# A change to a kernel

A Trainium2 kernel in raw Bass. Each change is traced through the code before it is run; then its result is given, and at the end why.

## The inputs

From the reference program:

~~~python
kernel_name = 'mk_conv_preact_d4_conv_nchw64_r2_c9aec5'
~~~

The reference program's inputs, by name, type and shape:

~~~text
x: float32 [4, 32, 96, 96]
L0_conv_w_qkv: float32 [96, 32]
L0_conv_rel_h: float32 [1, 14, 1, 4]
L0_conv_rel_w: float32 [1, 1, 14, 4]
L1_conv_W_ih: float32 [512, 32]
L1_conv_W_hh: float32 [512, 128]
L1_conv_b_ih: float32 [512]
L1_conv_b_hh: float32 [512]
L1_conv_W_lin: float32 [32, 128]
L1_conv_b_lin: float32 [32]
L2_conv_p_w: float32 [18, 32, 3, 3]
L2_conv_p_b: float32 [18]
L2_conv_m_w: float32 [9, 32, 3, 3]
L2_conv_m_b: float32 [9]
L2_conv_conv_w: float32 [32, 32, 3, 3]
L3_conv_M: float32 [8, 8]
~~~

## The kernel

This version passes the check below. Parts that the changes do not touch are left out, as marked.

~~~python
import itertools
from contextlib import ExitStack
import concourse.bass as bass
from concourse import mybir
F32 = mybir.dt.float32
BF16 = mybir.dt.bfloat16
I32 = mybir.dt.int32
U32 = mybir.dt.uint32
ALU = mybir.AluOpType
ACT = mybir.ActivationFunctionType
AX = mybir.AxisListType
P = 128
B, C, H, W = 4, 32, 96, 96
J = 4
R = H // J
HALO = 3
XR = R + 2 * HALO
GN_EPS = 1e-5
BLOCK = 8
WIN = BLOCK + 2 * HALO
HEADS = 4
D = C // HEADS
NB = 6
KEYS = WIN * WIN
HKEYS = KEYS // 2
HWIN = WIN // 2
QS = BLOCK * BLOCK
SCOLS = NB * BLOCK + 2 * HALO
NTERM = 6
ROWS = NTERM * 2 * D
NT = R // BLOCK
NG = 2 * NT
NU = NG * J
KR = 4
SLOTS = 3
PSLOTS = 4
K_TERMS = (slice(0, 3), slice(3, 5), slice(5, 6))
STORES = 6
HID = 128
CHUNKS = ((0, 8), (8, 24), (24, 48), (48, 96))
CHUNK = max(b - a for a, b in CHUNKS)
LIN = 8
GATE_OF = (1, 2, 0, 3)
BOTH_GATE_OF = (2, 0, 1, 3)
WARM = 4
HIST = 16
NTAP = 9
PADW = W + 2
NOFF = 2 * NTAP
NOUT = NOFF + NTAP
BLK = 32
NCOL = W // BLK
TROWS = R + 2
TABLE = TROWS * PADW * J
MROWS = 8
CH = MROWS * NCOL
OFFSET_ROWS = ((4, 8, 8, 4), (8, 8, 8), (8, 8, 8), (8, 8, 8))
CHUNK_OF = [(p, sum(rows[:m]), rows[m]) for p, rows in enumerate(OFFSET_ROWS) for m in range(len(rows))]
CHUNKS_UPTO = [sum(len(rows) for rows in OFFSET_ROWS[:p]) for p in range(B + 1)]
UNITS = R * NCOL
UNIT_AT = [(n, u) for n, (_, _, rows) in enumerate(CHUNK_OF) for u in range(rows * NCOL)]
GUNITS = NCOL
NGRP = UNITS // GUNITS
GN = GUNITS * BLK
ADDS = 2
NADD = NGRP // ADDS
SLOTS2 = 4
RING = 6
TURNS = [(r, r + 1) for r in range(1, R + 2, 2)] + [(0,)]
# ... lines 70 to 75 left out
FIRST = 4
# ... lines 77 to 107 left out
def due_parts():
    stages = [(6 + 3 * NU + W + prep_points(0), 0)]
    for p in range(1, B):
        stages += [(6 + 3 * NU, ATTENDED[p]), (W, STEPPED[p]), (prep_points(p), PREPARED[p])]
    stages += [(NT + 1, SHARED[0]), (NT + 1, SHARED[1]), (REST[0], SHARED[1] + REST[0]), (NT + 1, SHARED[2]),
               (REST[1] - FLUSH, B * UNITS), (FLUSH, B * UNITS)]
# ... lines 114 to 120 left out
def convolution_points(due):
    convolve_at, add_at = [], []
    for k in range(B * NGRP):
        at = first_point(due, GUNITS * (k + 1)) + 2
        if k % ADDS == 0 and k:
            at = max(at, add_at[-1] + 1)
        convolve_at.append(at)
        if k % ADDS == ADDS - 1:
            add_at.append(at + 2)
# ... lines 130 to 140 left out
def network(nc, x_in, l0, l1, l2, l3, out):
# ... lines 142 to 145 left out
    tables = [nc.dram_tensor(f"sample_table{p}", [TABLE, 4 * C], F32, kind="Internal").ap() for p in range(B)]
    k_parts = nc.dram_tensor("k_parts", [2, P, NTERM, NB * KEYS], BF16, kind="Internal").ap()
    q_parts = nc.dram_tensor("q_parts", [2, P, NTERM, NB * 2 * QS], BF16, kind="Internal").ap()
    x_parts = nc.dram_tensor("x_parts", [P, 3, W, R], BF16, kind="Internal").ap()
    ctx = ExitStack()
    with ctx:
        def sb(name, shape, dt=F32, where=ctx):
            return where.enter_context(nc.sbuf_tensor(name, shape, dt))
        def sem(name):
            return ctx.enter_context(nc.semaphore(name))
        x = sb("x", [P, B, XR, W])
# ... lines 157 to 167 left out
        blin = sb("blin", [P, 1])
        wout = sb("wout", [P, NTAP, J * C])
# ... lines 170 to 181 left out
        conv_stats = sb("conv_stats", [P, B, 6 * NADD])
        index = sb("index", [P, SLOTS2, CH, NTAP], I32)
        weight = sb("weight", [P, SLOTS2, CH, NTAP, 4])
        got = sb("got", [P, RING, NTAP, 4 * C])
        red = sb("red", [P, NTAP, 2 * C])
        samp = sb("samp", [P, NTAP, C])
        turned = sb("turned", [P, 2, NTAP, GN])
        scratch = weight[:, :, :, :, :].rearrange("p m u n q -> p (m u n q)")
# ... lines 190 to 195 left out
        with ExitStack() as a0:
# ... lines 197 to 204 left out
            v = sb("v", [HKEYS, 2, NB * 2, J, HEADS, D + 1], where=a0)
            pt = sb("pt", [HKEYS, PSLOTS, 2, 2, 2 * QS], where=a0)
# ... lines 207 to 210 left out
        with ExitStack() as a1:
            xs = sb("xs", [P, J, W, R], BF16, where=a1)
            xn = sb("xn", [P, CHUNK, R], where=a1)
            part = sb("part", [P, 3, CHUNK, R], BF16, where=a1)
# ... lines 215 to 218 left out
            hist = sb("hist", [HID, HIST, W], where=a1)
            ones = sb("ones", [96, 2 * W], BF16, where=a1)
            whh = sb("whh", [HID, 4 * HID], where=a1)
            wlin = sb("wlin", [HID, C], where=a1)
        with ExitStack() as a2:
            near = sb("near", [P, TROWS + 1, PADW + 1], where=a2)
            tab = sb("tab", [PADW, TROWS, J, 4 * C], where=a2)
            base = sb("base", [P, UNITS, NOFF], where=a2)
            cw = sb("cw", [P, NTAP, J * BLK], where=a2)
            ot = sb("ot", [P, CH * BLK], where=a2)
            raw = sb("raw", [P, CH, BLK], where=a2)
            pos = sb("pos", [P, CH, NOFF], where=a2)
            posi = sb("posi", [P, CH, NOFF], I32, where=a2)
            flo = sb("flo", [P, CH, NOFF], where=a2)
            gt = sb("gt", [P, CH, NOFF], where=a2)
            frac = sb("frac", [P, CH, NOFF], where=a2)
            rest = sb("rest", [P, CH, NOFF], where=a2)
            mask = sb("mask", [P, CH, NTAP], where=a2)
            mx0 = sb("mx0", [P, CH, NTAP], where=a2)
            mx1 = sb("mx1", [P, CH, NTAP], where=a2)
        with ExitStack() as a3:
            xr = sb("xr", [P, 2, NPAIR, P], where=a3)
            xt = sb("xt", [P, 2, NPAIR, P], where=a3)
        bank0 = ctx.enter_context(nc.psum_tensor("bank0", [P, 512], F32))
        gates_all = ctx.enter_context(nc.psum_tensor("gates", [P, 2048], F32))
        last = [ctx.enter_context(nc.psum_tensor(f"bank{i}", [P, 512], F32)) for i in range(5, 8)]
        bank = [bank0[:, :]] + [gates_all[:, 512 * i:512 * (i + 1)] for i in range(4)] + [b[:, :] for b in last]
# ... lines 246 to 251 stand in the diff
        misc_ps = bank[7]
        last_ps = (bank[7], bank[1])
        gate = [bank[1 + n][:, 0:2 * W] for n in range(4)]
        warm_ps = bank[7][:, 0:2 * W]
        lin_ps = bank[5][:, 0:LIN * R]
        turn_ps = bank[1:5]
        off_ps = bank[5:7]
        t_ps = bank[1:3]
        o_ps = bank[3:5]
        x_loaded = [[sem(f"x_loaded{p}{i}") for i in range(3)] for p in range(B)]
        quart_in = sem("quart_in")
        consts_in = sem("consts_in")
        later_in = sem("later_in")
        temps_in = sem("temps_in")
        pool_step = sem("pool_step")
        weights_ready = sem("weights_ready")
        fills_set = sem("fills_set")
        pool_passed = sem("pool_passed")
        pv_zero = sem("pv_zero")
        stats_done = sem("stats_done")
        gn_aggr = sem("gn_aggr")
        gn_mean = sem("gn_mean")
        gn_step = sem("gn_step")
        gn_dev = sem("gn_dev")
        gn_var = sem("gn_var")
        gn_std = sem("gn_std")
        gn_ready = sem("gn_ready")
        edges_zero = sem("edges_zero")
        pads_mean = sem("pads_mean")
        ones_set = sem("ones_set")
        ones_in = sem("ones_in")
        strip_ready = sem("strip_ready")
        win_ready = sem("win_ready")
        misc_done = sem("misc_done")
        k32_ready = sem("k32_ready")
        k_cast = sem("k_cast")
# ... lines 288 to 301 left out
        exp_done = sem("exp_done")
# ... lines 303 to 320 left out
        o_done = sem("o_done")
        if_done = sem("if_done")
        if_act = sem("if_act")
        f_act = sem("f_act")
        g_act = sem("g_act")
        i_act = sem("i_act")
        o_act = sem("o_act")
        prods_done = sem("prods_done")
        cell_done = sem("cell_done")
        tanh_done = sem("tanh_done")
        hid_done = sem("hid_done")
        lin_done = sem("lin_done")
        lin_added = sem("lin_added")
        halo_in = sem("halo_in")
        base_in = sem("base_in")
        taps_in = sem("taps_in")
        near_pads = sem("near_pads")
        near_ready = sem("near_ready")
        tab_turned = sem("tab_turned")
        tab_low = sem("tab_low")
        tab_high = sem("tab_high")
        tab_stored = sem("tab_stored")
        off_done = sem("off_done")
        off_out = sem("off_out")
        raw_done = sem("raw_done")
        mask_done = sem("mask_done")
# ... lines 347 to 352 stand in the diff
        samp_turned = sem("samp_turned")
        convolved = sem("convolved")
        rows_added = sem("rows_added")
        row_normed = sem("row_normed")
        row_turned = sem("row_turned")
        turned_out = sem("turned_out")
        row_multiplied = sem("row_multiplied")
        row_added = sem("row_added")
        out_stored = sem("out_stored")
        MATH = 21
        FIRST_CONSTS = 7
        LATER_CONSTS = 7
        TEMPS = 6
        def wait(eng, s, value):
            if value > 0:
                eng.wait_ge(s, value)
        def windows_of(strip_rows):
            (part, parts), (row, rows), (col, _) = strip_rows.ap
            return bass.AP(strip_rows.tensor, strip_rows.offset, [[part, parts], [BLOCK * col, NB], [row, rows], [col, WIN]])
        def image(p):
            return x[:, p, HALO:HALO + R, :]
        block = ctx.enter_context(nc.Block())
        @block.sync
        def _(sp):
            def load_x(p):
                for i in range(3):
                    rows = slice((0, 11, 19)[i], (11, 19, XR)[i])
                    sp.dma_start(x[:, p, rows, :], x_in[p, :, rows, :]).then_inc(x_loaded[p][i], 16)
            def store_k(p, G, i):
# ... lines 382 to 384 left out
                sp.dma_start(k_parts[G % 2, :, terms, :],
                             kp[:, i].rearrange("p b n -> p (b n)").unsqueeze(1).to_broadcast(
# ... lines 387 to 392 left out
            def stacks_free(p, G):
                for j in range(KR):
                    wait(sp, stacked[j], 32 * (NG * p + G - 1))
            def load_stack(p, U):
                G, j = U // J, U % J
                sp.wait_ge(parts_stored[G % 2], 16 * STORES * (NG // 2 * p + G // 2 + 1))
                wait(sp, st_done, NB * (NU * p + U - KR + 1))
# ... lines 400 to 407 left out
            def attention(p):
                wait(sp, tab_stored, 16 * len(TSTORES) * p)
# ... lines 410 to 434 left out
            def sequence_parts(p):
                sp.wait_ge(x_added, 2 * NG * (p + 1))
                for dst, src in ((whh[:, :], w_hh), (wlin[:, :], w_lin)):
# ... lines 438 to 446 left out
            def prepare(p):
                sp.wait_ge(lin_added, W // LIN * (p + 1))
                wait(sp, tab_stored, 16 * len(TSTORES) * p)
                sp.dma_start(base[:, :, :].rearrange("p u n -> p (u n)"), pix_base).then_inc(base_in, 16)
                sp.dma_start(cw[:, :, :].rearrange("p t o -> p (t o)"), conv_w).then_inc(taps_in, 16)
                sp.dma_start(x[C:P, p, HALO - 1, :], x[0:P - C, p, HALO + R - 1, :]).then_inc(halo_in, 16)
                sp.dma_start(x[0:P - C, p, HALO + R, :], x[C:P, p, HALO, :]).then_inc(halo_in, 16)
# ... lines 454 to 465 left out
            for dst, src in ((hrows[:, :, :, :, :].rearrange("p b k s c -> p (b k s c)"), head_rows),
                             (blin[:, :], b_lin), (wout[:, :, :].rearrange("p t o -> p (t o)"), out_w), (obias[:, :], out_bias)):
# ... lines 468 to 470 left out
            for p in range(1, B):
                load_x(p)
            for p in range(B):
# ... lines 474 to 476 left out
            for p in range(B):
                store_rows(p)
            sp.wait_ge(out_stored, 16 * NT * B)
        @block.gpsimd
        def _(pool):
# ... lines 482 to 508 left out
            for p in range(B):
                pool.wait_ge(tab_stored, 16 * len(TSTORES) * (p + 1))
                for u in range(UNITS):
                    uu = UNITS * p + u
                    chunk, i = UNIT_AT[uu]
                    if i == 0:
                        pool.wait_ge(index_ready, chunk + 1)
                    wait(pool, reduced, uu - RING + 1)
                    pool.sem_inc(pool_passed, 1)
                    for n in range(NTAP):
                        at = index[:, chunk % SLOTS2, i, n:n + 1].bitcast(U32)
                        pool.indirect_dma_start(
                            out=got[:, uu % RING, n, :], out_offset=None, in_=tables[p],
                            in_offset=bass.IndirectOffsetOnAxis(ap=at, axis=0)).then_inc(gathered[uu % RING], 16)
        @block.scalar
        def _(act):
# ... lines 525 to 537 left out
            def attention(p):
# ... lines 539 to 546 left out
                def read_q(G):
                    GG = NG * p + G
                    act.wait_ge(misc_done, NM * p + MISC_NUMBER["q", G, 0] + 1)
                    wait(act, q_split, GG)
# ... lines 551 to 554 left out
                def cast_q(G, i):
                    GG = NG * p + G
                    if i == 0:
                        wait(act, parts_stored[(GG - 1) % 2], 16 * STORES * ((GG - 1) // 2 + 1))
                        act.wait_ge(q32_ready, 2 * GG + 2)
                    else:
                        act.wait_ge(q_rest, GG + 1)
                    act.activation(qp[:, i], q32[:, :, :, :], ACT.Copy).then_inc(q_cast, 1)
                def cast_k(G, i):
                    GG = NG * p + G
                    if i == 0:
                        wait(act, parts_stored[(GG - 1) % 2], 16 * STORES * ((GG - 1) // 2 + 1))
                        act.wait_ge(k32_ready, 2 * GG + 2)
                    else:
                        act.wait_ge(k_rest, GG + 1)
                    act.activation(kp[:, i], k32[:, :, :], ACT.Copy).then_inc(k_cast, 1)
                def read_v(G, i):
                    act.wait_ge(misc_done, NM * p + MISC_NUMBER["v", G, i] + 1)
                    if NG * p + G >= 2:
                        act.wait_ge(pv_done, NB * (NU * p + J * (G - 1)))
                    act.activation(v[:, G % 2, 4 * i:4 * i + 4, :, :, 0:D].rearrange("p t b h d -> p t (b h) d"),
                                   misc_ps[0:HKEYS, :].rearrange("p (t m d) -> p t m d", t=4, d=D), ACT.Copy).then_inc(v_ready, 1)
                def read_o(G, i):
                    GG = NG * p + G
                    act.wait_ge(misc_done, NM * p + MISC_NUMBER["o", G, i] + 1)
                    wait(act, x_added, 2 * (GG - 1) + i + 1)
                    rows = last_ps[i] if G == NG - 1 else misc_ps
                    act.activation(sums_in[:, i].rearrange("p k n -> p (k n)"), rows[:, 0:NB * QS], ACT.Copy).then_inc(sums_in_done, 1)
                def exps(U, blk):
                    n = NB * (NU * p + U) + blk
                    act.wait_ge(st_done, n + 1)
                    wait(act, pv_done, n - PSLOTS + 1)
                    act.activation(pt[:, n % PSLOTS].rearrange("p a c n -> p (a c n)"), st_ps[n % SLOTS][0:HKEYS, :],
                                   ACT.Exp).then_inc(exp_done, 1)
                normalise()
                if p == 0:
                    act.wait_ge(consts_in, 16 * 6)
                act.activation(v[:, :, :, :, :, D:D + 1].rearrange("p l t b h d -> p (l t b h) d"),
                               ident[0:HKEYS, 0:1].unsqueeze(1).to_broadcast([HKEYS, 2 * NB * 2 * J * HEADS, 1]), ACT.Copy,
                               scale=0.0, bias=1.0).then_inc(ones_set, 1)
                windows(0)
                cast_k(0, 0)
                read_q(0)
                cast_q(0, 0)
                cast_k(0, 1)
                cast_q(0, 1)
                for i in range(3):
                    read_v(0, i)
                cast_k(1, 0)
                read_q(1)
                cast_q(1, 0)
                cast_k(1, 1)
                cast_q(1, 1)
                for U in range(NU):
                    G, b = U // J, U % J
                    for s in range(3):
                        exps(U, 2 * s)
                        exps(U, 2 * s + 1)
                        use = last_use(G, b, s)
                        if use and use[0] == "q":
                            read_q(use[1])
                        if use and use[0] == "o":
# ... lines 617 to 632 left out
            def lstm(p):
# ... lines 634 to 647 left out
                for t in range(W):
# ... lines 649 to 669 left out
                    for k, at in ((2, 2), (3, 10)):
                        if t in (at, at + 2):
                            cast_part(k, (t - at) // 2)
            def prepare(p):
# ... lines 674 to 685 left out
                def offsets(n):
                    wait(act, raw_done, n)
                    cols = CHUNK_OF[n][2] * NCOL * BLK // 2
                    for half in range(2):
                        act.wait_ge(off_done, 2 * n + half + 1)
                        act.activation(ot[:, cols * half:cols * (half + 1)], off_ps[half][:, 0:cols], ACT.Identity,
                                       bias=obias[:, 0:1]).then_inc(off_out, 1)
                def masks(n):
                    N = CHUNK_OF[n][2] * NCOL
                    act.wait_ge(raw_done, n + 1)
                    wait(act, chain, MATH * n)
# ... lines 697 to 699 left out
                wait(act, tab_stored, 16 * len(TSTORES) * p)
                for a in range(1, R, 8):
                    near_rows(a, a + 8)
                for i in range(len(TURNS)):
                    if i == 4:
                        act.wait_ge(halo_in, 32 * (p + 1))
                        near_rows(R + 1, R + 3)
# ... lines 707 to 711 left out
            def transform(p):
                def normed(r):
                    n = NT * p + r
                    wait(act, row_turned, n - 1)
# ... lines 716 to 718 left out
                def evacuate(r):
                    n = NT * p + r
                    act.wait_ge(row_turned, n + 1)
                    wait(act, row_multiplied, n - 1)
# ... lines 723 to 726 left out
                act.wait_ge(tab_stored, 16 * len(TSTORES) * B)
# ... lines 728 to 731 left out
            for p in range(B):
# ... lines 733 to 735 left out
            for p in range(B):
                transform(p)
        @block.vector
        def _(dve):
# ... lines 740 to 743 left out
            adds_done = 0
            def combine(p, kind, records):
                nonlocal gn_count
                i = gn_count
                par = p % 2
                dve.wait_ge(stats_done, records_made)
                of = conv_stats[:, p, 0:6 * records] if kind == 3 else stats[:, par, kind, 0:6 * records]
                dve.bn_aggr(mv[:, :], of).then_inc(gn_aggr, 1)
                dve.wait_ge(gn_mean, i + 1)
                dve.tensor_copy(mean[:, par, kind:kind + 1], mean_ps).then_inc(gn_step, 1)
                dve.wait_ge(gn_step, 3 * i + 1)
                dve.tensor_tensor(dev[:, :], mv[:, 0:1], mean[:, par, kind:kind + 1], ALU.subtract).then_inc(gn_step, 1)
                dve.wait_ge(gn_step, 3 * i + 2)
                dve.scalar_tensor_tensor(out=var[:, :], in0=dev[:, :], scalar=dev[:, 0:1], in1=mv[:, 1:2],
                                         op0=ALU.mult, op1=ALU.add).then_inc(gn_dev, 1)
                dve.wait_ge(gn_std, i + 1)
                dve.reciprocal(rstd[:, par, kind:kind + 1], std[:, :]).then_inc(gn_step, 1)
                dve.wait_ge(gn_step, 3 * i + 3)
                dve.scalar_tensor_tensor(out=shift[:, par, kind:kind + 1], in0=mean[:, par, kind:kind + 1], scalar=-1.0,
                                         in1=rstd[:, par, kind:kind + 1], op0=ALU.mult, op1=ALU.mult).then_inc(gn_ready, 1)
                gn_count += 1
                dve.wait_ge(gn_ready, gn_count)
            def record(p, kind, k, pixels):
                nonlocal records_made
                to = conv_stats[:, p, 6 * k:6 * k + 6] if kind == 3 else stats[:, p % 2, kind, 6 * k:6 * k + 6]
                dve.bn_stats(to, pixels).then_inc(stats_done, 1)
# ... lines 770 to 778 stand in the diff
                dve.wait_ge(weighted, uu + 1)
                dve.tensor_tensor(red[:, :, :], got[:, slot, :, 0:2 * C], got[:, slot, :, 2 * C:4 * C], ALU.add).then_inc(reduced, 1)
            def turn(uu):
                k, i = uu // GUNITS, uu % GUNITS
                dve.wait_ge(reduced, uu + 1)
                wait(dve, samp_turned, uu)
                dve.tensor_tensor(samp[:, :, :], red[:, :, 0:C], red[:, :, C:2 * C], ALU.add).then_inc(summed, 1)
                dve.wait_ge(summed, uu + 1)
                if i == 0:
                    wait(dve, convolved, k - 1)
                dve.transpose(turned[:, k % 2, :, BLK * i:BLK * (i + 1)], samp[:, :, :]).then_inc(samp_turned, 1)
            def add_rows(n):
                p, k = n // NADD, n % NADD
                dve.wait_ge(convolved, ADDS * (n + 1))
                rows = image(p)[:, ADDS * k:ADDS * (k + 1), :].rearrange("p h w -> p (h w)")
                dve.tensor_tensor(rows, out_ps[n % 2], rows, ALU.add).then_inc(rows_added, 1)
                dve.wait_ge(rows_added, n + 1)
                record(p, 3, k, rows)
            def point():
                nonlocal point_count, parts_done, adds_done
                i = point_count
                point_count += 1
                while parts_done < DUE[i]:
                    if parts_done % PARTS == 0:
                        weigh(parts_done // PARTS)
                    elif parts_done % PARTS == 1:
# ... lines 805 to 808 left out
                while adds_done < B * NADD and ADD_AT[adds_done] <= i:
# ... lines 810 to 814 left out
            def attention(p):
# ... lines 816 to 827 left out
                def read_k(G, i):
                    GG = NG * p + G
                    dve.wait_ge(misc_done, NM * p + MISC_NUMBER["k", G, i] + 1)
                    if i == 0:
                        wait(dve, k_split, GG)
                    half = slice(HKEYS * i, HKEYS * (i + 1))
                    dve.tensor_tensor(k32[:, :, half].rearrange("p b (i j) -> p b i j", j=WIN),
                                      windows_of(misc_ps[:, 0:HWIN * SCOLS].rearrange("p (i j) -> p i j", j=SCOLS)),
                                      relb[:, half].rearrange("p (i j) -> p i j", j=WIN).unsqueeze(1).to_broadcast([P, NB, HWIN, WIN]),
# ... lines 837 to 895 left out
                wait(dve, tab_stored, 16 * len(TSTORES) * p)
# ... lines 897 to 905 left out
                dve.tensor_scalar(x[P - C:P, p, HALO + R:XR, :], x[P - C:P, p, HALO + R:XR, :], 0.0, mean[P - C:P, p % 2, 0:1],
# ... lines 907 to 960 left out
                                rest_k(G + 2)
                            if (b, s) == (3, 2):
                                split_k(G + 2)
                        point()
                    read_sums(U)
                    if b == 0 and G + 3 < NG:
                        load_strip(G + 3)
                for i in range(2):
                    add_attention(NG - 1, i)
            def lstm(p):
                def columns(k):
                    first, last = CHUNKS[k]
                    n = len(CHUNKS) * p + k
                    if k >= 1:
                        dve.wait_ge(parts_out, 16 * n)
                    dve.tensor_scalar(xn[:, 0:last - first], image(p).rearrange("p f t -> p t f")[:, first:last, :],
                                      mean[:, p % 2, 1:2], rstd[:, p % 2, 1:2], ALU.subtract, ALU.mult).then_inc(y_ready, 1)
                def rest_part(k):
                    T = CHUNKS[k][1] - CHUNKS[k][0]
                    dve.wait_ge(part_cast, 2 * (len(CHUNKS) * p + k) + 1)
                    dve.tensor_tensor(xn[:, 0:T], xn[:, 0:T], part[:, 0, 0:T], ALU.subtract).then_inc(y_rest, 1)
                def last_part(k):
                    T = CHUNKS[k][1] - CHUNKS[k][0]
                    dve.wait_ge(part_cast, 2 * (len(CHUNKS) * p + k) + 2)
                    dve.tensor_tensor(part[:, 2, 0:T], xn[:, 0:T], part[:, 1, 0:T], ALU.subtract).then_inc(part_ready, 1)
                def add_linear(g):
                    n = W // LIN * p + g
                    dve.wait_ge(lin_done, n + 1)
                    cols = image(p)[:, :, LIN * g:LIN * (g + 1)]
                    dve.scalar_tensor_tensor(out=cols, in0=lin_ps.rearrange("p (t f) -> p f t", f=R), scalar=blin[:, 0:1],
                                             in1=cols, op0=ALU.add, op1=ALU.add).then_inc(lin_added, 1)
                    if g % 2 == 1:
                        dve.wait_ge(lin_added, n + 1)
                        k = g // 2
                        record(p, 2, k, image(p)[:, :, 2 * LIN * k:2 * LIN * (k + 1)])
                combine(p, 1, 6)
                dve.memset(ones[:, :], 1.0).then_inc(bias_ones, 1)
                dve.memset(gc[:, 1, :], 0.0).then_inc(cell_zero, 1)
                for k in range(2):
                    columns(k)
                    rest_part(k)
                    last_part(k)
                dve.wait_ge(cell_zero, p + 1)
                if p == 0:
                    dve.wait_ge(later_in, 16 * 4)
                for t in range(W):
                    tt = W * p + t
                    if p == 0:
                        dve.wait_ge(f_act, tt + 1)
                        dve.tensor_tensor(prod[:, 1, :], sig[:, 0, :], gc[:, 1, :], ALU.mult).then_inc(prods_done, 1)
                        dve.wait_ge(g_act, tt + 1)
                        dve.wait_ge(i_act, tt + 1)
                        dve.tensor_tensor(prod[:, 0, :], sig[:, 1, :], gc[:, 0, :], ALU.mult).then_inc(prods_done, 1)
                        dve.wait_ge(prods_done, 2 * (tt + 1))
                    else:
                        dve.wait_ge(if_act, tt - W + 1)
                        dve.tensor_tensor(prod[:, :, :].rearrange("p k n -> p (k n)"), sig[:, 0:2].rearrange("p k n -> p (k n)"),
                                          gc[:, :, :].rearrange("p k n -> p (k n)"), ALU.mult).then_inc(prods_done, 1)
                        dve.wait_ge(prods_done, W + tt + 1)
# ... lines 1020 to 1022 left out
                    dve.tensor_tensor(hist[:, t % HIST, :], sig[:, 2, :], tcell[:, :], ALU.mult).then_inc(hid_done, 1)
                    if t % LIN == 2 and t > LIN:
                        add_linear(t // LIN - 1)
                    for k, at in ((2, 1), (3, 9)):
                        if t == at:
                            columns(k)
                        if t == at + 2:
                            rest_part(k)
                        if t == at + 4:
                            last_part(k)
                    point()
                add_linear(W // LIN - 1)
            def prepare(p):
# ... lines 1036 to 1047 left out
                dve.tensor_scalar(x[P - C:P, p, HALO + R:HALO + R + 2, :], x[P - C:P, p, HALO + R:HALO + R + 2, :], 0.0,
# ... lines 1049 to 1051 left out
                wait(dve, tab_stored, 16 * len(TSTORES) * p)
# ... lines 1053 to 1061 left out
            def pixel_math(n):
                p, first, N = CHUNK_OF[n][0], NCOL * CHUNK_OF[n][1], NCOL * CHUNK_OF[n][2]
                k = n * MATH
                assert n < SLOTS2 or parts_done // PARTS >= sum(NCOL * rows for _, _, rows in CHUNK_OF[:n - SLOTS2 + 1])
# ... lines 1066 to 1070 left out
                rows, cols = flo[:, 0:N, 0:NTAP], flo[:, 0:N, NTAP:NOFF]
                part_of = gt[:, 0:N, 0:NTAP]
                flat = gt[:, 0:N, NTAP:NOFF]
# ... lines 1074 to 1076 left out
                wait(dve, mask_done, n)
# ... lines 1078 to 1087 left out
                then(dve.tensor_scalar(part_of, rows, float(R), None, ALU.is_ge))
                for j in range(2, J):
                    then(dve.scalar_tensor_tensor(out=part_of, in0=rows, scalar=float(R * j), in1=part_of, op0=ALU.is_ge, op1=ALU.add))
                then(dve.scalar_tensor_tensor(out=flat, in0=cols, scalar=float(TROWS), in1=rows, op0=ALU.mult, op1=ALU.add))
                then(dve.tensor_scalar(flat, flat, float(J), None, ALU.mult))
                dve.scalar_tensor_tensor(out=index[:, n % SLOTS2, 0:N], in0=part_of, scalar=float(1 - R * J), in1=flat,
                                         op0=ALU.mult, op1=ALU.add).then_inc(index_ready, 1)
                dve.wait_ge(mask_done, n + 1)
                then(dve.tensor_tensor(mx0[:, 0:N, :], mask[:, 0:N, :], rest[:, 0:N, 0:NTAP], ALU.mult))
                then(dve.tensor_tensor(mx1[:, 0:N, :], mask[:, 0:N, :], frac[:, 0:N, 0:NTAP], ALU.mult))
                for q, (mxq, fy) in enumerate(((mx0, rest), (mx0, frac), (mx1, rest), (mx1, frac))):
                    dve.tensor_tensor(weight[:, n % SLOTS2, 0:N, :, q], mxq[:, 0:N, :], fy[:, 0:N, NTAP:NOFF], ALU.mult).then_inc(chain, 1)
# ... lines 1100 to 1103 left out
            def transform(p):
# ... lines 1105 to 1113 left out
                for r in range(NT):
                    add(r)
                    if p < B - 1:
                        point()
                if p < B - 1:
                    point()
            for p in range(B):
# ... lines 1121 to 1130 left out
        def _(pe):
# ... lines 1132 to 1142 left out
            def convolve(k):
                n = k // ADDS
                pe.wait_ge(samp_turned, GUNITS * (k + 1))
                if k % ADDS == 0:
                    wait(pe, rows_added, n)
                at = GN * (k % ADDS)
                for tap in range(NTAP):
                    mm = pe.matmul(out_ps[n % 2][:, at:at + GN], wout[:, tap, :], turned[:, k % 2, tap, :], start=(tap == 0), stop=(tap == NTAP - 1))
                mm.then_inc(convolved, 1)
            def point():
# ... lines 1153 to 1155 left out
                while groups_done < B * NGRP and CONVOLVE_AT[groups_done] <= i:
# ... lines 1157 to 1161 left out
            def attention(p):
                def misc_free(n):
                    if n == 0:
                        wait(pe, sums_in_done, 2 * NG * p)
# ... lines 1166 to 1177 left out
                def out_rows(to, i, columns):
                    N = BLOCK * NB * BLOCK // 2
                    for k in range(2):
                        for slot in range(2):
                            for j in columns:
                                mm = pe.matmul(to[C * j:C * (j + 1), N * k:N * (k + 1)], hrows[:, i, k, slot, :],
                                               osb[:, j, :].rearrange("p (t s q) -> p s t q", s=2, q=QS)[:, slot],
                                               start=(slot == 0), stop=(slot == 1))
                    return mm
                def project(kind, G, i):
                    GG = NG * p + G
                    misc_free(MISC_NUMBER[kind, G, i])
                    if kind == "v":
                        pe.wait_ge(win_ready, GG + 1)
                        for t in range(4):
                            blk, chunk = (4 * i + t) // 2, t % 2
                            mm = pe.matmul(misc_ps[0:HKEYS, P * t:P * (t + 1)], xwin[:, blk, HKEYS * chunk:HKEYS * (chunk + 1)],
                                           wv[:, :], start=True, stop=True)
                    elif kind == "o":
# ... lines 1197 to 1199 left out
                        mm = out_rows(misc_ps, i, range(J))
                    elif kind == "k":
                        pe.wait_ge(strip_ready, GG + 1)
                        mm = pe.matmul(misc_ps[:, 0:HWIN * SCOLS], wk[:, :], strip[:, G % 2, HWIN * i:HWIN * (i + 1), :], start=True, stop=True)
                    else:
                        pe.wait_ge(strip_ready, GG + 1)
                        mm = pe.matmul(misc_ps[:, 0:NB * QS], wq[:, :], strip[:, G % 2, HALO:HALO + BLOCK, HALO:HALO + NB * BLOCK],
                                       start=True, stop=True)
                    mm.then_inc(misc_done, 1)
                def maxima(U):
                    misc_free(MISC_NUMBER["max", U, 0])
                    pe.wait_ge(s_read, NB * (NU * p + U + 1))
                    pe.transpose(misc_ps[0:2 * NB, 0:P], mx[:, U % 2].rearrange("p a k -> p (a k)"), ident[:, :]).then_inc(misc_done, 1)
                def fill(U, j):
                    UU = NU * p + U
                    if j == 0:
                        pe.wait_ge(stacked[U % KR], 32 * (UU // KR + 1))
                    f = NB * UU + j
                    wait(pe, s_read, f - 1)
                    for k in range(2):
                        blk = 2 * (j % 3) + k
                        mm = pe.matmul(s_ps[j % 2][:, KEYS * k:KEYS * (k + 1)],
                                       qst[0:ROWS, U % KR, j // 3, blk].rearrange("p s q -> p (s q)"),
                                       kst[0:ROWS, U % KR, j // 3, blk, :], start=True, stop=True)
                    mm.then_inc(s_filled, 1)
                def turned_scores(U, blk):
                    UU = NU * p + U
                    n = NB * UU + blk
                    if blk == 0:
                        pe.wait_ge(m_placed[U % KR], 32 * (UU // KR + 1))
                    wait(pe, exp_done, n - SLOTS + 1)
                    for pair in range(2):
                        for chunk in range(2):
                            at = P * (2 * pair + chunk)
                            mm = pe.matmul(st_ps[n % SLOTS][0:HKEYS, at:at + P],
                                           kst[0:ROWS + 2, U % KR, pair, blk, HKEYS * chunk:HKEYS * (chunk + 1)],
                                           qst[0:ROWS + 2, U % KR, pair, blk].rearrange("p s q -> p (s q)"), start=True, stop=True)
                    mm.then_inc(st_done, 1)
                def sums(U, s):
                    UU = NU * p + U
                    G, j = U // J, U % J
                    n = NB * UU + 2 * s
                    if s == 0:
                        pe.wait_ge(v_ready, 3 * (NG * p + G) + 3)
                        wait(pe, pv_read, UU)
                    pe.wait_ge(exp_done, n + 2)
                    for chunk in range(2):
                        for k in range(2):
                            for pair in range(2):
                                at = C * (2 * k + pair)
                                mm = pe.matmul(pv_ps[at:at + 2 * (D + 1), 2 * QS * s:2 * QS * (s + 1)],
                                               v[:, G % 2, 2 * (2 * s + k) + chunk, j, 2 * pair:2 * pair + 2, :].rearrange("p h d -> p (h d)"),
                                               pt[:, (n + k) % PSLOTS, pair, chunk, :], start=(chunk == 0), stop=(chunk == 1))
                            if chunk == 1:
                                mm.then_inc(pv_done, 1)
                point()
                combine()
                if p == 0:
                    pe.wait_ge(consts_in, 16 * 6)
                pe.wait_ge(edges_zero, 2 * (p + 1))
                for G in range(2):
                    for i in range(2):
                        project("k", G, i)
                    if G == 1:
# ... lines 1264 to 1310 left out
            def lstm(p):
                def both_inputs(first):
# ... lines 1313 to 1315 left out
                    wait(pe, o_act, W * p + first)
                    xin = xs[:, :, first:first + 2, :].rearrange("p j t f -> p t j f")
                    for n, g in enumerate(BOTH_GATE_OF):
# ... lines 1319 to 1321 left out
                        mm = pe.matmul(gate[n], bw[0:96, w], ones[0:96, :], start=False, stop=(first == 0), skip_group_check=True)
                        if first == 0 and n != 1:
                            mm.then_inc((g_done, None, if_done, o_done)[n], 1)
                def both_recurrence(t):
                    pe.wait_ge(hid_done, W * p + t)
                    h = W * (t % 2)
                    for n, g in enumerate(BOTH_GATE_OF):
                        mm = pe.matmul(gate[n][:, h:h + W], whh[:, HID * g:HID * (g + 1)], hist[:, (t - 1) % HIST, :], start=False, stop=True,
                                       skip_group_check=True)
                        if n != 1:
                            mm.then_inc((g_done, None, if_done, o_done)[n], 1)
                def inputs(first, last, gates):
# ... lines 1334 to 1337 left out
                    for n in gates:
                        w = slice(HID * GATE_OF[n], HID * (GATE_OF[n] + 1))
                        at = W * ((first + n // 2) % 2)
                        pre = gate[n][:, at:at + W * (last - first)]
                        pe.matmul(pre, wa[:, w], xin, start=True, stop=False, skip_group_check=True)
                        pe.matmul(pre, wb[:, w], xin, start=False, stop=False, skip_group_check=True)
                        mm = pe.matmul(pre, bw[0:96, w], ones[0:96, 0:W * (last - first)], start=False, stop=(first == 0), skip_group_check=True)
                        if first == 0:
                            mm.then_inc((f_done, g_done, i_done, o_done)[n], 1)
                def inputs_ahead(t):
                    if t + 1 == W:
                        return
                    if t % 2 == 1:
                        pe.wait_ge(g_act, W * p + t + 1)
                        inputs(t + 1, t + 3, (0, 1))
                    else:
                        pe.wait_ge(o_act, W * p + t + 1)
                        inputs(t + 1, min(t + 3, W), (2, 3))
                def recurrence(t):
                    pe.wait_ge(hid_done, W * p + t)
                    for n in range(4):
                        h = W * ((t + n // 2) % 2)
                        pe.matmul(gate[n][:, h:h + W], whh[:, HID * GATE_OF[n]:HID * (GATE_OF[n] + 1)], hist[:, (t - 1) % HIST, :],
                                  start=False, stop=True, skip_group_check=True).then_inc((f_done, g_done, i_done, o_done)[n], 1)
                def keep_warm():
                    for i in range(WARM):
                        pe.matmul(warm_ps, wa[:, HID * (i % 4):HID * (i % 4 + 1)], xs[:, :, 0:2, :].rearrange("p j t f -> p t j f"),
                                  start=True, stop=True)
                def linear(g):
                    wait(pe, lin_added, W // LIN * p + g)
                    at = LIN * g % HIST
                    for j in range(J):
                        mm = pe.matmul(lin_ps[C * j:C * (j + 1), :], wlin[:, :], hist[:, at:at + LIN, R * j:R * (j + 1)], start=True, stop=True)
                    mm.then_inc(lin_done, 1)
                combine()
                if p == 0:
                    pe.wait_ge(weights_ready, 1)
                    pe.wait_ge(later_in, 16 * 4)
                pe.wait_ge(bias_ones, p + 1)
                pe.wait_ge(steps_in, 32 * (p + 1))
                if p == 0:
                    inputs(0, 2, (0, 1))
                    inputs(0, 1, (2, 3))
                else:
                    both_inputs(0)
                for t in range(W):
                    if p == 0:
                        if t > 0:
                            recurrence(t)
                        if t < W - 1:
                            keep_warm()
                        inputs_ahead(t)
                    else:
                        if t > 0:
                            both_recurrence(t)
                        if t % 2 == 1 and t + 1 < W:
                            both_inputs(t + 1)
                    if t % LIN == 0 and t > 0:
                        linear(t // LIN - 1)
                    elif p == 0 and t < W - 1:
                        keep_warm()
                    point()
                pe.wait_ge(hid_done, W * (p + 1))
                linear(W // LIN - 1)
            def prepare(p):
                def turn(i):
# ... lines 1404 to 1407 left out
                    for n, r in enumerate(TURNS[i]):
                        dst = turn_ps[i % 4][0:PADW, 2 * P * n:2 * P * (n + 1)].rearrange("p (j s c) -> p s j c", j=J, c=C)
                        for s in range(2):
                            mm = pe.transpose(dst[:, s], near[:, r, s:s + PADW], ident[:, :])
                    mm.then_inc(tab_turned, 1)
                def offsets(n):
# ... lines 1414 to 1416 left out
                    for half in range(2):
                        wait(pe, off_out, 2 * (n - 1) + half + 1)
                        for tap in range(NTAP):
                            top = first + rows // 2 * half + tap // 3
                            mm = pe.matmul(off_ps[half][:, 0:rows // 2 * W], cw[:, tap, :],
                                           near[:, top:top + rows // 2, tap % 3:tap % 3 + W], start=(tap == 0), stop=(tap == NTAP - 1))
                        mm.then_inc(off_done, 1)
# ... lines 1424 to 1434 left out
            def transform(p):
                def turn(r):
                    n = NT * p + r
                    pe.wait_ge(row_normed, n + 1)
                    wait(pe, turned_out, 2 * n)
                    for c in range(NPAIR):
                        i = c // FIRST
                        mm = pe.transpose(t_ps[i][:, P * (c - FIRST * i):P * (c - FIRST * i + 1)], xr[:, r % 2, c, :], ident[:, :])
                    mm.then_inc(row_turned, 1)
                def multiply(r):
                    n = NT * p + r
                    pe.wait_ge(turned_out, 2 * n + 2)
                    wait(pe, row_added, 2 * n)
                    for c in range(NPAIR):
                        i = c // FIRST
                        mm = pe.matmul(o_ps[i][:, P * (c - FIRST * i):P * (c - FIRST * i + 1)], xt[:, r % 2, c, :], kron[:, :],
                                       start=True, stop=True)
                    mm.then_inc(row_multiplied, 1)
                combine()
                turn(0)
                for r in range(NT):
# ... lines 1456 to 1458 left out
                    if p < B - 1:
                        point()
                if p < B - 1:
# ... lines 1462 to 1464 left out
            for p in range(B):
# ... lines 1466 to 1474 left out
def kernel(**inputs):
# ... lines 1476 to 1516 left out
    conv_w = np.zeros((C, NTAP, BLK), np.float32)
    conv_w[:, :, 0:NOUT] = np.concatenate([a["L2_conv_p_w"], a["L2_conv_m_w"]]).transpose(1, 2, 3, 0).reshape(C, NTAP, NOUT)
    bias = np.zeros((J, BLK), np.float32)
    bias[:, 0:NOUT] = np.concatenate([a["L2_conv_p_b"], a["L2_conv_m_b"]])
    tap = np.arange(NTAP)
    base = np.zeros((P, R, NCOL, 2, NTAP), np.float32)
    base[:, :, :, 0, :] = 1 + (R * (p // BLK))[:, None, None, None] + np.arange(R)[:, None, None] + (tap // 3 - 1)
    base[:, :, :, 1, :] = 1 + (p % BLK)[:, None, None, None] + BLK * np.arange(NCOL)[:, None] + (tap % 3 - 1)
    out_w = a["L2_conv_conv_w"].transpose(1, 2, 3, 0).reshape(C, NTAP, C)
# ... lines 1526 to 1534 left out
    x_in = put("x_in", np.stack([padded[:, :, R * j:R * j + XR] for j in range(J)], axis=1).reshape(B, P, XR, W))
    out = nc.dram_tensor("out", [B, P, R, W], F32, kind="ExternalOutput").ap()
    network(nc, x_in, l0, l1, l2, l3, out)
    result = run_bass_kernel_spmd(nc, [arrays], core_ids=[0])
    return result.results[0]["out"].reshape(B, J, C, R, W).transpose(0, 2, 1, 3, 4).reshape(B, C, H, W)
~~~

## The check

Each version is built for the chip and then run in the instruction-level simulator with its race detector on. The run must end, and the outputs must be finite and agree with the reference within bounds. A version can fail by a data race, a semaphore race, a deadlock, NaN or inf, wrong values, a read of memory that it has not written, or a refusal by the build. The simulator fills memory that was never written with NaN and refuses most reads of bytes that still belong to an earlier tile.

## Change 1, to the kernel above

~~~diff
--- before.py
+++ after.py
@@ -246,6 +246,7 @@
         out_ps = [bank[0][:, ADDS * GN * i:ADDS * GN * (i + 1)] for i in range(2)]
         mean_ps = bank[0][:, 2 * ADDS * GN:2 * ADDS * GN + 1]
         var_ps = bank[0][:, 2 * ADDS * GN + 1:2 * ADDS * GN + 2]
+        weight_ps = bank[0][:, 388:388 + GUNITS * NTAP * 4]
         s_ps = bank[1:3]
         st_ps = bank[3:6]
         pv_ps = bank[6]
@@ -347,6 +348,7 @@
         chain = sem("chain")
         index_ready = sem("index_ready")
         gathered = [sem(f"gathered{i}") for i in range(RING)]
+        weights_placed = sem("weights_placed")
         weighted = sem("weighted")
         reduced = sem("reduced")
         summed = sem("summed")
@@ -770,9 +772,15 @@
                 records_made += 1
             def weigh(uu):
                 slot, (chunk, at) = uu % RING, UNIT_AT[uu]
+                if uu % GUNITS == 0:
+                    wait(dve, weighted, uu)
+                    dve.tensor_copy(weight_ps, weight[:, chunk % SLOTS2, at:at + GUNITS].rearrange("p u n k -> p (u n k)")).then_inc(
+                        weights_placed, 1)
                 dve.wait_ge(gathered[slot], 16 * NTAP * (uu // RING + 1))
+                dve.wait_ge(weights_placed, uu // GUNITS + 1)
                 corners = got[:, slot, :, :].rearrange("p n (k c) -> p (n k) c", c=C)
-                w = weight[:, chunk % SLOTS2, at].rearrange("p n k -> p (n k)").unsqueeze(2).to_broadcast([P, NTAP * 4, C])
+                col = NTAP * 4 * (uu % GUNITS)
+                w = weight_ps[:, col:col + NTAP * 4].unsqueeze(2).to_broadcast([P, NTAP * 4, C])
                 dve.tensor_tensor(corners, corners, w, ALU.mult).then_inc(weighted, 1)
             def halve(uu):
                 slot = uu % RING
~~~

### Trace

1. The diff, hunk by hunk.
- Hunk 1 adds `weight_ps`, columns 388 to 388 + 3·9·4 = 496 of PSUM `bank0`, which also holds `out_ps`, `mean_ps` and `var_ps`.
- Hunk 2 adds the semaphore `weights_placed`.
- Hunk 3, in `weigh(uu)`: at every third unit VectorE waits on `weighted` and copies three units of `weight` into `weight_ps`. Every unit waits on `weights_placed`, and the multiply reads `w` from PSUM instead of SBUF.

2. Layout. NCOL = 96/32 = 3, GUNITS = 3, GN = 96, ADDS·GN = 192. `out_ps[0]` is columns 0–191, `out_ps[1]` 192–383, `mean_ps` 384, `var_ps` 385. `weight_ps` at 388–495 overlaps none and ends below 512.

3. Operands. The copy writes fp32 to PSUM from VectorE, a 4-byte dtype, which is legal. The multiply has `corners` in SBUF and one tensor input in PSUM. The Trainium skill, "PSUM — Partial Sum Buffer", allows a VectorE instruction at most one PSUM tensor input, and that is met. Shapes: source [P, 3·9·4 = 108], destination 108 columns; `w` is 36 columns broadcast to [128, 36, 32], equal to `corners`.

4. Does a group of three units cross a chunk? Each chunk has `rows * NCOL` units, 12 or 24, so chunks start at multiples of 3. uu = 0 gives (0, 0), uu = 9 gives (0, 9) with slice 9:12, uu = 12 gives (1, 0). UNITS = 72; the last group starts at uu = 285, chunk 12, at = 21, slice 21:24 within CH = 24. `col` is 0, 36, 72. All values read were written by `pixel_math` for 0:N.

5. Counts. One copy per group increments `weights_placed`. uu = 0, 1, 2 wait for 1, uu = 150 for 51, uu = 287 for 96; each is met by a copy earlier in the same stream. Overwriting `weight_ps` at uu = 3 follows `wait(dve, weighted, 3)`, which covers the multiplies of units 0–2. Only VectorE increments either semaphore, so each value has one meaning.

6. Reading `weight`. The copy stands before the `gathered[slot]` wait. That wait led back only to `index_ready`, which is incremented before the four `weight` writes, so it never ordered them. The order must come from a wait on `chain`; lines 1100 to 1103 are left out, so this is not decided here. The slot `chunk % SLOTS2` is now read earlier, so the assert on `parts_done` still guards its reuse.

7. Do the new accesses share bank 0 with TensorE unordered? The same PSUM page states that two engines on one bank and quadrant at once collide even on disjoint columns, and that guarding goes by bank, not address. `convolve(k)` writes `out_ps[n % 2]` on all 128 partitions of bank 0. Its waits are `pe.wait_ge(samp_turned, GUNITS * (k + 1))` and, for even k, `wait(pe, rows_added, n)`. Before the change the printed VectorE accesses to bank 0 were `add_rows` and `combine`. `add_rows(n)` waits `convolved >= 2(n + 1)`, and `convolve(2n + 2)` waits `rows_added >= n + 1`, although it writes the other half. The printed code thus keeps the engines apart by bank.

8. First trips. `convolve(0)` needs `samp_turned >= 3`, from `turn(2)`, and nothing else. After `turn(2)` VectorE runs further `weigh` calls. `turn(uu)` waits on `convolved` only at i = 0, for k − 1: `turn(3)` waits for 0, no wait, and `turn(6)` waits for 1. `weigh(6)` precedes `turn(6)`, since `turn(6)` needs `reduced >= 7`. The waits in `weigh` are `weighted`, `gathered` and `weights_placed`; none names `convolved`. Through `gathered`, GpSimd waits on `reduced`, `index_ready` and `tab_stored`, not on a convolution of this image. The order of the parts in `point` is partly left out (lines 805 to 808), but `convolve_at` puts group k two points after its due point and `add_at` two points later again, so `weigh` calls lie between `turn(2)` and any wait on `convolved`. Those read columns 388–495 of bank 0, and at multiples of 3 write them, while none of the waits in `weigh` orders them against the nine matmuls of `convolve(0)`.

9. Middle and last trips. For k = 50, `convolve(50)` follows `turn(152)` and `add_rows(24)`; VectorE next learns of it at `turn(156)` or `add_rows(25)`, with `weigh` calls of units up to 156 in between. The same gap recurs in each group; only the last, k = 95, has no `weigh` after `turn(287)`.

10. Other places. `start=(tap == 0)` clears written-bits and not data, and `weight_ps` is never a matmul target, so its values are kept. TensorE's writes of `mean_ps` and `var_ps` are left out and not judged. No new wait depends on another engine, so no deadlock arises.

11. Weighing. Bounds, shapes, counts and operand rules close. The missing order between TensorE's writes in `convolve` and VectorE's accesses to `weight_ps` in bank 0 holds in nearly every group, starting at `convolve(0)`, and ranks first. The undecided `chain` order would be the same class. The expected result is a PSUM bank conflict reported as a data race.

Verdict before the run: it fails with a data race (chance of passing: 14 in 100).

### Result

The version failed with a data race.

~~~text
PsumBankConflict: PSUM bank conflict (core 0): PE WRITE(bank0) and the earlier DVE WRITE(bank0) both use PSUM bank 0, partitions 0-31, and nothing orders them: the earlier instruction is DVE instruction #921 and engine PE is only synchronized with DVE instructions through #917.
Prior Instruction I-18018 : DVE TensorCopy wait:S[weighted]>=3 out=[dt.float32@bank0_set+388:[[512, 128], [1, 108]]] in=[dt.float32@weight_set+108:[[3456, 128], [1, 108]]]  update:S[weights_placed]++1
Current Instruction I-30857 :  PE Matmult wait:S[samp_turned]>=3 out=[dt.float32@bank0_set:[[512, 128], [1, 96]]] in=[dt.float32@turned_set:[[1728, 128], [1, 96]], dt.float32@wout_set:[[1152, 128], [1, 128]]] start_tensor_calc=True stop_tensor_calc=False tile_size=(128, 128) tile_position=(0, 0) 
~~~

## Trying a fix

Step 8 found it: VectorE's copy #921 into `weight_ps` follows `turn(2)`, and TensorE is only synchronized through #917 at `convolve(0)`. A repair must give `weight_ps` a VectorE-only bank; new waits on `convolved` could block `add_rows` or later points.

~~~diff
--- before.py
+++ after.py
@@ -33,5 +33,5 @@
 NU = NG * J
 KR = 4
-SLOTS = 3
+SLOTS = 2
 PSLOTS = 4
 K_TERMS = (slice(0, 3), slice(3, 5), slice(5, 6))
@@ -247,7 +247,7 @@
         mean_ps = bank[0][:, 2 * ADDS * GN:2 * ADDS * GN + 1]
         var_ps = bank[0][:, 2 * ADDS * GN + 1:2 * ADDS * GN + 2]
-        weight_ps = bank[0][:, 388:388 + GUNITS * NTAP * 4]
+        weight_ps = bank[5][:, 0:GUNITS * NTAP * 4]
         s_ps = bank[1:3]
-        st_ps = bank[3:6]
+        st_ps = bank[3:5]
         pv_ps = bank[6]
         misc_ps = bank[7]
@@ -255,7 +255,7 @@
         gate = [bank[1 + n][:, 0:2 * W] for n in range(4)]
         warm_ps = bank[7][:, 0:2 * W]
-        lin_ps = bank[5][:, 0:LIN * R]
+        lin_ps = bank[6][:, 0:LIN * R]
         turn_ps = bank[1:5]
-        off_ps = bank[5:7]
+        off_ps = bank[6:8]
         t_ps = bank[1:3]
         o_ps = bank[3:5]
~~~

Bank 5 then serves VectorE's weights alone: `st_ps` keeps banks 3 and 4, `lin_ps` takes bank 6 after attention's `pv_ps`, and `off_ps` takes 6 and 7 in `prepare`. With `SLOTS` at 2, `turned_scores` waits one exponential sooner; ScalarE's other reads fall between pairs, so a deadlock is unlikely. The left-out attention order, and the handover of banks 6 and 7 between stages, remain the risk. Chance of passing: 77 in 100.

The patched version passed the check.

The run confirms the bank moves together with two score slots; no hunk ran alone, and the patched version was not run on a chip. It cures the fault: no other printed engine access uses bank 5 now.

It gives up the third `st_ps` buffer in all images, even image 0, when no parts are due. "Waits one exponential sooner" misleads: for the same block `turned_scores` now waits for one exponential more. "Must" is too strong: waits that order both engines on bank 0 would also meet the rule, provided that they do not deadlock. The message does not say which instruction #917 is. The deadlock forecast guessed at left-out lines.

## Why change 1 failed

The rule comes from the Trainium skill, "PSUM — Partial Sum Buffer": two engines must be ordered per bank × quadrant, even on disjoint columns. Before the change, `add_rows` used this bank safely through `convolved` and `rows_added`, and `weigh` read SBUF.

A chip is exposed too (not run): overlap raises `PSUM_COLLISION`, status 1004, and a colliding VectorE write is mostly dropped.

The trace in hindsight. Steps 7 and 8 decided it. Step 8 argued from `weigh(6)`; the message shows the copy of `weigh(3)`.

Step 6 is false in "led back only to `index_ready`": GpSimd also waits on `tab_stored` and `reduced`, as step 8 lists, so neither "never ordered them" nor "must come from a wait on `chain`" was shown.

Steps 8 and 9 rested partly on the left-out order of parts in `point`; the message settles it for group 0 only. Step 8's "two points after its due point" is a minimum: for even k above 0, `max(at, add_at[-1] + 1)` can put the convolution later. Step 9 looked at `convolved` alone: a VectorE wait on a later TensorE increment, such as `misc_done` in `read_k`, also covers the convolution, so neither "next learns of it" nor the same gap in each group was shown. The second suspicion, the order of the `weight` writes before the copy, rested on left-out lines: the patched version keeps `weigh` unchanged and the simulator reports nothing there, so the check did not bear the suspicion out.

To carry over. When an operand moves into spare columns of a PSUM bank, list every other engine that touches that bank and quadrant, and find a wait that orders each against the new reads and writes; disjoint columns give no protection.
